# A change to a kernel

A Trainium2 kernel in raw Bass. Each change is traced through the code before it is run; then its result is given, and at the end why.

## The inputs

From the reference program:

~~~python
kernel_name = 'mk_xattn_ffn_d1_seqx_r4_7cec41'
~~~

The reference program's inputs, by name, type and shape:

~~~text
x: float32 [32, 256, 256]
ctx_1024: float32 [32, 77, 256]
mask_BxS2_bk0: bool [32, 77]
L0_xattn_ln_x_g: float32 [256]
L0_xattn_ln_x_b: float32 [256]
L0_xattn_ln_l_g: float32 [256]
L0_xattn_ln_l_b: float32 [256]
L0_xattn_q_gamma: float32 [64]
L0_xattn_k_gamma: float32 [64]
L0_xattn_W_q: float32 [256, 256]
L0_xattn_W_kv: float32 [256, 512]
L0_xattn_W_out: float32 [256, 256]
L0_xattn_b_out: float32 [256]
L0_ffn_gate_weight: float32 [8, 256]
L0_ffn_gate_bias: float32 [8]
L0_ffn_up_weights: float32 [8, 128, 256]
L0_ffn_down_weights: float32 [8, 256, 128]
L0_ffn_shared_up_weight: float32 [512, 256]
L0_ffn_shared_down_weight: float32 [256, 512]
~~~

## The kernel

This version passes the check below. Parts that the changes do not touch are left out, as marked.

~~~python
from contextlib import ExitStack
from itertools import accumulate
import concourse.bass as bass
from concourse import mybir
F32 = mybir.dt.float32
F32R = mybir.dt.float32r
BF16 = mybir.dt.bfloat16
I32 = mybir.dt.int32
U32 = mybir.dt.uint32
U8 = mybir.dt.uint8
ALU = mybir.AluOpType
ACT = mybir.ActivationFunctionType
# ... lines 13 to 15 left out
MASKED = 3.0e38
# ... lines 17 to 24 stand in the diff
    B, S, D = x.shape
    C = ctx_in.shape[1]
    P = 128
    DH = q_gamma.shape[0]
    H = D // DH
    T = S // P
    FT = D // P
    KEYS = S + C
# ... lines 33 to 35 left out
    E = gate_t.shape[1]
# ... lines 37 to 44 left out
    SPARSE = sum(SEGMENTS)
    GROUPS = SPARSE // 2
    ROWS = S
    CAP = max(SEGMENTS) * S
    ends = list(accumulate(SEGMENTS))
    segment_of = [s for s, n in enumerate(SEGMENTS) for _ in range(n)]
    tile_counts = [(n * S * TOP_K + E * (ROWS - 1)) // ROWS for n in SEGMENTS]
    tile_base = [0] + list(accumulate(tile_counts))
    TILES = tile_base[-1]
    NT = max(tile_counts)
    REGION = CAP + ROWS
# ... lines 56 to 77 stand in the diff
    combined = [c for b in range(B) for c in gather_in[b]] + late
    turn = {c: k for k, c in enumerate(combined)}
    assert sorted(combined) == list(range(SPARSE))
    pairs_of = [2 if f < SPARSE else PAIRS for f in range(B)]
    pairs_to = [0] + list(accumulate(pairs_of))
    downs_to = [0] + list(accumulate(1 if f < SPARSE else E + 1 for f in range(B)))
    accs_to = [0] + list(accumulate(1 if f < SPARSE else ACC for f in range(B)))
    def job(f):
        return f // 2 if f < SPARSE else GROUPS + f - SPARSE
    xs = [nc.dram_tensor(f"xs_{i}", (SEG_ROWS, D), F32) for i in range(len(SEGMENTS))]
    ys = [nc.dram_tensor(f"ys_{i}", (tile_counts[i] * ROWS, D), F32) for i in range(len(SEGMENTS))]
# ... lines 89 to 92 left out
    with ExitStack() as stack:
        def sb(name, shape, dt=F32):
            return stack.enter_context(nc.sbuf_tensor(name, shape, dt))
        def sem(name):
            return stack.enter_context(nc.semaphore(name))
        ident = sb("ident", [P, P])
# ... lines 99 to 108 left out
        stage = sb("stage", [P, 8 * 4 * D])
# ... lines 110 to 117 stand in the diff
        x1 = stage[:, 28 * D:32 * D].rearrange("p (r t d) -> p r t d", r=2, t=T)
# ... lines 119 to 205 left out
        place = sb("place", [P, 2 * T, E])
        pick_w = sb("pick_w", [P, GROUPS, 2 * T * TOP_K])
        pick_row = sb("pick_row", [P, 2, 2 * T * TOP_K], U32)
# ... lines 209 to 218 left out
        tile_at = sb("tile_at", [1, TILES], I32)
        pad_at = sb("pad_at", [1, len(SEGMENTS), E], I32)
        tile_e = sb("tile_e", [1, TILES], I32)
# ... lines 222 to 228 stand in the diff
        relu2 = sb("relu2", [P, 2, 2 * S])
        HID_RING = 3
        hid_hi = sb("hid_hi", [P, HID_RING, 2 * S], F32R)
        hid_lo = sb("hid_lo", [P, HID_RING, 2 * S], F32R)
# ... lines 233 to 235 left out
        up_ps = stack.enter_context(nc.psum_tensor("up_ps", [P, 2, 512], F32))
        down_ps = stack.enter_context(nc.psum_tensor("down_ps", [P, 2, 512], F32))
        weights_in, up_in, down_in = sem("weights_in"), sem("up_in"), sem("down_in")
        vectors_in = sem("vectors_in")
        x_loaded, c_loaded, mask_loaded = sem("x_loaded"), sem("c_loaded"), sem("mask_loaded")
# ... lines 241 to 250 stand in the diff
        xt_ps, tile_up_ps, tile_down_ps, place_ps = sem("xt_ps"), sem("tile_up_ps"), sem("tile_down_ps"), sem("place_ps")
        xt_hi_done, xt_lo_done, y_done = sem("xt_hi_done"), sem("xt_lo_done"), sem("y_done")
        tile_relu_done, tile_relu2_done = sem("tile_relu_done"), sem("tile_relu2_done")
        tile_hi_done, tile_lo_done = sem("tile_hi_done"), sem("tile_lo_done")
        sel_done, hot_step, pick_w_done, place_step, pick_row_done = (sem("sel_done"), sem("hot_step"), sem("pick_w_done"),
                                                                      sem("place_step"), sem("pick_row_done"))
        table_step, sum_step, sum_done, row_step = sem("table_step"), sem("sum_step"), sem("sum_done"), sem("row_step")
# ... lines 258 to 286 left out
        TABLE_STEPS = 12
        READ = TOP_K * T * DMA
        SPREAD = 2 * READ
# ... lines 290 to 292 left out
        def tile_segment(n):
            return max(i for i in range(len(SEGMENTS)) if tile_base[i] <= n)
        def placing(b):
            g = (b - 3) // 2
            return g if b % 2 == 1 and 0 <= g < GROUPS else None
# ... lines 298 to 301 left out
        def _(sp):
# ... lines 303 to 310 left out
            def store(f):
                if f < SPARSE:
                    sp.wait_ge(acc_done, accs_to[f + 1])
                    sp.dma_start(base_d[f].rearrange("(t p) d -> p t d", p=P), acc[:]).then_inc(base_stored, DMA)
                else:
                    sp.wait_ge(acc_done, accs_to[f + 1])
                    sp.dma_start(out[f].rearrange("(t p) d -> p t d", p=P), acc[:]).then_inc(stored, DMA)
            def keep_weights():
                sp.wait_ge(w_hi_done, 3)
                sp.wait_ge(w_lo_done, 3)
                for half, (up, down) in enumerate(((up_hi, down_hi), (up_lo, down_lo))):
                    for k in range(FT):
                        cols = slice(half * D + k * P, half * D + (k + 1) * P)
                        sp.dma_start(up_d[:, :, cols].rearrange("e p c -> p e c"),
                                     up[:, k, FS * P:F * P].rearrange("p (e c) -> p e c", e=E).bitcast(F32)
                                     ).then_inc(scratch_in, DMA)
                    sp.dma_start(down_d[:, :, half * D:(half + 1) * D].rearrange("e p n -> p e n"),
                                 down[:, FS:F, :].bitcast(F32)).then_inc(scratch_in, DMA)
            def clear_spare():
# ... lines 330 to 332 left out
                for seg in range(len(SEGMENTS)):
                    for i in range(SPARE):
                        row = E * REGION + i * ROWS
                        sp.dma_start(xs[seg][row:row + ROWS, :].rearrange("(p t) d -> p t d", t=T), zero).then_inc(zero_in, DMA)
            def pad(seg):
                sp.wait_ge(table_step, (seg + 1) * TABLE_STEPS)
                sp.wait_ge(zero_in, (1 + len(SEGMENTS) * SPARE) * DMA)
# ... lines 340 to 382 stand in the diff
                if use > 0:
                    sp.wait_ge(sum_stored[ring], use * DMA)
                sp.dma_start(summed[:, ring, :, :], base_d[c].rearrange("(t p) d -> p t d", p=P)).then_inc(base_in[ring], DMA)
            def store_sum(c):
                ring, use = row_sem(c)
                sp.wait_ge(sum_done, turn[c] + 1)
# ... lines 389 to 397 left out
            def step(b, experts, following):
                if following and b > 0:
# ... lines 400 to 402 left out
                if b == 2:
# ... lines 404 to 419 stand in the diff
                load_base(c)
                store_sum(c)
            store(B - 1)
            sp.wait_ge(stored, (B - SPARSE) * DMA)
            for ring in range(2):
                sp.wait_ge(sum_stored[ring], len(combined[ring::2]) * DMA)
        @block.tensor
        def _(pe):
            def split_product(out_ap, stationary, moving, first, last):
                (s_hi, s_lo), (m_hi, m_lo) = stationary, moving
                nc.tensor.matmul(out_ap, s_hi, m_hi, start=first, stop=False)
                nc.tensor.matmul(out_ap, s_hi, m_lo, start=False, stop=False)
# ... lines 432 to 451 stand in the diff
                    pe.wait_ge(q_lo_done, b)
                for ft in range(FT):
                    up_bank_free(ft)
                    for t in range(T):
                        nc.tensor.transpose(up_ps[:, ft, t * P:(t + 1) * P], x_hat[:, t, ft * P:(ft + 1) * P], ident[:])
                    nc.tensor.transpose(up_ps[:, ft, S:KEYS], c_hat[:, ft * P:(ft + 1) * P],
                                        ident[0:C, 0:C]).then_inc(lnt_ps, 1)
# ... lines 459 to 558 left out
            def project_out(b, t, following):
                if following:
                    pe.wait_ge(ln_full_done, (b + 2) * FT)
                else:
                    up_bank_free(1)
                pe.wait_ge(at_hi_done, b * T + t + 1)
                pe.wait_ge(at_lo_done, b * T + t + 1)
                for k in range(FT):
                    cols = slice(t * P, (t + 1) * P)
                    last = split_product(up_ps[:, 1, t * D:(t + 1) * D], (at_hi[:, k, cols], at_lo[:, k, cols]),
                                         (w_hi[:, k, 3 * D:4 * D], w_lo[:, k, 3 * D:4 * D]), k == 0, k == FT - 1)
                if t == T - 1:
                    last.then_inc(out_ps, 1)
# ... lines 572 to 589 left out
            def up(b, p, first, following=True):
                if first and p == 0:
                    pe.wait_ge(w_lo_done, 3)
                if p == 0:
                    pe.wait_ge(x2_hi_done, (b + 1) * FT)
                    pe.wait_ge(x2_lo_done, (b + 1) * FT)
                    if following:
                        pe.wait_ge(q_lo_done, b + 2)
                up_bank_free(p % 2)
                pairs_read[p % 2] = pairs_to[b] + p + 1
                for j in range(2):
                    for k in range(FT):
                        cols = slice((2 * p + j) * P, (2 * p + j + 1) * P)
                        last = split_product(up_ps[:, p % 2, j * S:(j + 1) * S], (up_hi[:, k, cols], up_lo[:, k, cols]),
                                             (x2_hi[:, k, :], x2_lo[:, k, :]), k == 0, k == FT - 1)
                last.then_inc(up_done, 1)
# ... lines 606 to 609 left out
            def down_shared(b, t):
                if t == 0:
                    pe.wait_ge(hid_hi_done, pairs_to[b] + SP_PAIRS)
                    pe.wait_ge(hid_lo_done, pairs_to[b] + SP_PAIRS)
                    down_bank_free(0)
                for f in range(FS):
                    last = split_product(down_ps[:, 0, t * D:(t + 1) * D], hidden(f, t),
                                         (down_hi[:, f, :], down_lo[:, f, :]), f == 0, f == FS - 1)
                if t == T - 1:
                    last.then_inc(down_done, 1)
                    acc_read[0] = accs_to[b] + 1
# ... lines 621 to 631 left out
            def place_tokens(g):
# ... lines 633 to 636 left out
                for q in range(2 * T):
                    n = 2 * T - q
                    last = nc.tensor.matmul(attn_ps[:, 3, 64 + (q + 1) * E:64 + (2 * T + 1) * E], ones[:],
                                            sel[:, q, :].unsqueeze(1).to_broadcast([P, n, E]),
# ... lines 641 to 665 stand in the diff
                pe.wait_ge(tile_lo_done, n + 1)
                down_bank_free(0)
                for t in range(T):
                    rows = slice(t * P, (t + 1) * P)
# ... lines 670 to 683 stand in the diff
                f, f_first = (b - 1, isinstance(b, int) and b == 1)
                dense = experts and f >= SPARSE
# ... lines 686 to 737 stand in the diff
                transpose_probs(b, 7)
# ... lines 739 to 760 stand in the diff
            pe.wait_ge(w_lo_done, 1)
# ... lines 762 to 766 left out
            up(B - 1, 0, False, False)
            router(B - 1)
# ... lines 769 to 782 left out
        def _(act):
# ... lines 784 to 821 left out
            def softmax(b, u, first):
                act.wait_ge(neg_max_done, b * T + u // H + 1)
                if not first:
                    act.wait_ge(row_inv_done, b * T)
                nc.scalar.activation(masked[:, u, :], masked[:, u, :], ACT.Exp, bias=neg_max[:, u:u + 1],
                                     scale=q_scale[:, u:u + 1], accum_out=row_sum[:, u:u + 1]).then_inc(prob_done, 1)
# ... lines 828 to 839 left out
            def attn_high(b, t, first):
# ... lines 841 to 844 left out
                nc.scalar.activation(at_hi[:, :, cols], attn[:, :, cols], ACT.Copy).then_inc(at_hi_done, 1)
            def x2_high(b, first):
                if not first:
                    act.wait_ge(up_done, pairs_to[b])
                for ft, bank in enumerate((attn_ps[:, 3, 0:S], up_ps[:, 1, 0:S])):
                    act.wait_ge(x2t_ps, b * FT + ft + 1)
                    nc.scalar.activation(x2_hi[:, ft, :], bank, ACT.Copy).then_inc(x2_hi_done, 1)
# ... lines 852 to 858 left out
            def hidden(b, p, first):
                k = pairs_to[b] + p
                act.wait_ge(up_done, k + 1)
                nc.scalar.activation(relu_sb[:, p % 2, :], up_ps[:, p % 2, :], ACT.Relu).then_inc(relu_done, 1)
# ... lines 863 to 865 left out
                    act.wait_ge(hid_lo_done, k - 1)
# ... lines 867 to 896 stand in the diff
                f, f_first = b - 1, isinstance(b, int) and b == 1
                dense = experts and f >= SPARSE
                if first:
# ... lines 900 to 905 stand in the diff
                    act.wait_ge(down_in, DMA)
                    split_hi(2, down_hi[:], down_stage)
                if experts:
# ... lines 909 to 954 stand in the diff
# ... lines 955 to 967 left out
        def _(dve):
# ... lines 969 to 1256 left out
            def find_rows(seg):
# ... lines 1258 to 1260 left out
                for g in range((ends[seg] - SEGMENTS[seg]) // 2, ends[seg] // 2):
# ... lines 1262 to 1266 left out
                    dve.wait_ge(jump_done, seg + 1)
# ... lines 1268 to 1272 left out
                    nc.vector.tensor_tensor(pick_from[:, g, :], row, shift[:], ALU.add).then_inc(pick_from_done, 1)
            def xt_low(n):
                dve.wait_ge(xt_hi_done, n + 1)
                nc.vector.tensor_tensor(xt_lo[:], down_ps[:, 1, :].rearrange("p (k s) -> p k s", k=FT), xt_hi[:],
                                        ALU.subtract).then_inc(xt_lo_done, 1)
            def tile_high(n):
                dve.wait_ge(tile_relu2_done, n + 1)
# ... lines 1280 to 1290 stand in the diff
                g, q = c // 2, c % 2 * T
# ... lines 1292 to 1294 left out
                for j in range(TOP_K):
                    for t in range(T):
                        if j > 0:
                            dve.wait_ge(sum_step, turn[c] * T + t + 1)
                        last = nc.vector.scalar_tensor_tensor(
# ... lines 1300 to 1305 left out
            def hidden_high(b, p):
                dve.wait_ge(relu2_done, pairs_to[b] + p + 1)
                if b <= SPARSE:
                    used = {0: 0, 1: 0, 2: 0, 3: 1, 4: 1, 5: 3}[p]
                else:
                    used = {0: -4, 1: -2, 2: 0, 3: 1, 4: 1, 5: 3}[p]
                if downs_to[b] + used > 0:
                    dve.wait_ge(down_done, downs_to[b] + used)
                nc.vector.tensor_copy(hid_hi[:, p % HID_RING, :], relu2[:, p % 2, :]).then_inc(hid_hi_done, 1)
            def add_shared(b):
                dve.wait_ge(down_done, downs_to[b] + 1)
                if b == 0:
                    dve.wait_ge(zero_in, (1 + len(SEGMENTS) * SPARE) * DMA)
                if b > 0:
                    dve.wait_ge(base_stored, min(b, SPARSE) * DMA)
                if b > SPARSE:
                    dve.wait_ge(stored, (b - SPARSE) * DMA)
                nc.vector.tensor_tensor(acc[:], down_ps[:, 0, :].rearrange("p (t d) -> p t d", d=D), x1[:, b % 2, :, :],
                                        ALU.add).then_inc(acc_done, 1)
# ... lines 1325 to 1333 left out
            def split_lo(dst, src, hi):
                nc.vector.tensor_tensor(dst, src, hi, ALU.subtract).then_inc(w_lo_done, 1)
            def step(b, experts, following):
                first = isinstance(b, int) and b == 0
                f, f_first = b - 1, isinstance(b, int) and b == 1
                dense = experts and f >= SPARSE
                group = experts and not dense and f % 2 == 1
                def high(p):
                    if dense:
                        hidden_high(f, p)
                def add(e):
                    if dense:
                        add_expert(f, e)
                def routing(*levels):
                    if dense or group:
# ... lines 1349 to 1357 stand in the diff
                if first:
                    dve.wait_ge(w_hi_done, 2)
                    split_lo(up_lo[:], up_stage, up_hi[:])
                    dve.wait_ge(w_hi_done, 3)
# ... lines 1362 to 1414 stand in the diff
                    ln_high(b + 1, False)
                if b - 1 in ends:
# ... lines 1417 to 1429 stand in the diff
                if following:
# ... lines 1431 to 1443 stand in the diff
            last.then_inc(head_sel_done, 1)
            for j in range(TOP_K):
# ... lines 1446 to 1484 left out
        def _(pool):
# ... lines 1486 to 1519 left out
            def hidden_low(b, p):
                pool.wait_ge(hid_hi_done, pairs_to[b] + p + 1)
                nc.gpsimd.tensor_tensor(hid_lo[:, p % HID_RING, :], relu2[:, p % 2, :], hid_hi[:, p % HID_RING, :],
                                        ALU.subtract).then_inc(hid_lo_done, 1)
# ... lines 1524 to 1543 stand in the diff
                seg = segment_of[c]
# ... lines 1545 to 1552 stand in the diff
                        pool.indirect_dma_start(yg[:, ring, j, t, :], None, ys[seg][:, :],
                                                bass.IndirectOffsetOnAxis(pick_from[:, g, col:col + 1], 0)
                                                ).then_inc(gathered[ring], DMA)
            def step(b, experts, following):
                first = isinstance(b, int) and b == 0
                f = b - 1
                dense = experts and f >= SPARSE
# ... lines 1560 to 1595 stand in the diff
                rows = slice(h * DH, (h + 1) * DH)
# ... lines 1597 to 1602 left out
            nc.gpsimd.memset(mask_row[:, 0:S], 0.0)
# ... lines 1604 to 1641 left out
def kernel(x, ctx_1024, mask_BxS2_bk0, L0_xattn_ln_x_g, L0_xattn_ln_x_b, L0_xattn_ln_l_g, L0_xattn_ln_l_b,
# ... lines 1643 to 1649 left out
    up, down = np.asarray(L0_ffn_up_weights), np.asarray(L0_ffn_down_weights)
    experts, inner, dim = up.shape
# ... lines 1652 to 1660 left out
    for name, a in zip(_INS, given):
        a = np.ascontiguousarray(a)
        arrays[f"in_{name}"] = a
        args.append(nc.dram_tensor(f"in_{name}", a.shape, mybir.dt.from_np(a.dtype), kind="ExternalInput").ap())
# ... lines 1665 to 1668 left out
~~~

## The check

Each version is built for the chip and then run in the instruction-level simulator with its race detector on. The run must end, and the outputs must be finite and agree with the reference within bounds. A version can fail by a data race, a semaphore race, a deadlock, NaN or inf, wrong values, a read of memory that it has not written, or a refusal by the build. The simulator fills memory that was never written with NaN and refuses most reads of bytes that still belong to an earlier tile.

## Change 1, to the kernel above

~~~diff
--- before.py
+++ after.py
@@ -17,8 +17,9 @@
 ROUTED_SCALE = 2.5
 DMA = 16
 TOP_K = 2
-SEGMENTS = (4, 10, 8, 4)
-SLOT_STEPS = ((6, 16), (16, 24), (24, 28), (28, 30))
+SEGMENTS = (4, 8, 8)
+TILE_SITES = ((59, 131), (131, 203), (203, 256))
+SITES = 9
 GATHERS = 2
 def build(nc, x, ctx_in, mask, g_x, b_x, g_l, b_l, q_gamma, k_gamma, w_q, w_kv, w_out, b_out,
           gate_t, gate_bias, up_t, down_t, out):
@@ -56,22 +57,23 @@
     SPARE = E - 1
     SEG_ROWS = E * REGION + SPARE * ROWS
     assert all(n % 2 == 0 for n in SEGMENTS) and SPARSE < B
-    slots_in = {b: [] for b in range(B)}
-    for seg, (start, stop) in enumerate(SLOT_STEPS):
-        first_tile, m = tile_base[seg], tile_counts[seg]
-        assert start >= ends[seg] + 2
-        for k in range(m + 2):
-            b = start + k * (stop - start) // (m + 2)
-            slots_in[b].append(tuple(first_tile + k - lag if 0 <= k - lag < m else None for lag in (2, 1, 0)))
-    PLACES = (1, 2, 0, 4, 3, 5, 6, 7)
-    def slots_at(b, place):
-        n = len(slots_in[b])
-        places = sorted(PLACES[i % len(PLACES)] for i in range(n))
-        return [slot for slot, at in zip(slots_in[b], places) if at == place]
+    tile_at_site = {(b, s): [] for b in range(B) for s in range(SITES)}
+    last_step = []
+    for seg, (start, stop) in enumerate(TILE_SITES):
+        m = tile_counts[seg]
+        assert start >= SITES * (ends[seg] + 2) + 5 and 2 * m <= stop - start
+        for k in range(m):
+            at = start + k * (stop - start) // m
+            for lag, what in ((4, "down"), (2, "up"), (0, "turn")):
+                tile_at_site[divmod(at + lag, SITES)].append((what, tile_base[seg] + k))
+        last_step.append((at + 4) // SITES)
+    order = {"down": 0, "up": 1, "turn": 2}
+    for pieces in tile_at_site.values():
+        pieces.sort(key=lambda piece: order[piece[0]])
     gather_in, queue = {}, []
     for b in range(B):
-        for seg, (start, stop) in enumerate(SLOT_STEPS):
-            if stop == b:
+        for seg, (start, stop) in enumerate(TILE_SITES):
+            if last_step[seg] + 1 == b:
                 queue += range(ends[seg] - SEGMENTS[seg], ends[seg])
         gather_in[b], queue = queue[:GATHERS], queue[GATHERS:]
     late = queue
@@ -110,8 +112,8 @@
         w_stage = stage[:, 0:8 * D].rearrange("p (k n) -> p k n", k=FT)
         up_stage = stage[:, 8 * D:20 * D].rearrange("p (k n) -> p k n", k=FT)
         down_stage = stage[:, 20 * D:32 * D].rearrange("p (f n) -> p f n", f=F)
-        xg = stage[:, 0:4 * D].rearrange("p (r t d) -> p r t d", r=2, t=T)
-        y_sb = stage[:, 4 * D:8 * D].rearrange("p (r n) -> p r n", r=2)
+        xg = stage[:, 0:6 * D].rearrange("p (r t d) -> p r t d", r=3, t=T)
+        y_sb = stage[:, 6 * D:8 * D].rearrange("p (r n) -> p r n", r=1)
         yg = stage[:, 8 * D:16 * D].rearrange("p (r j t d) -> p r j t d", r=2, j=TOP_K, t=T)
         summed = stage[:, 16 * D:20 * D].rearrange("p (r t d) -> p r t d", r=2, t=T)
         x2_hat = stage[:, 20 * D:28 * D].rearrange("p (r t d) -> p r t d", r=4, t=T)
@@ -222,7 +224,7 @@
         up_w = sb("up_w", [P, 2, 2 * D], F32R)
         down_w = sb("down_w", [P, 3, 2 * D], F32R)
         xt_hi, xt_lo = sb("xt_hi", [P, FT, S], F32R), sb("xt_lo", [P, FT, S], F32R)
-        tile_relu = sb("tile_relu", [P, 2, S])
+        tile_relu = sb("tile_relu", [P, S])
         tile_relu2 = sb("tile_relu2", [P, S])
         tile_hi, tile_lo = sb("tile_hi", [P, S], F32R), sb("tile_lo", [P, S], F32R)
         relu_sb = sb("relu_sb", [P, 2, 2 * S])
@@ -241,10 +243,10 @@
         stored = sem("stored")
         scratch_in, base_stored, scattered = sem("scratch_in"), sem("base_stored"), sem("scattered")
         zero_tile, zero_in, padded = sem("zero_tile"), sem("zero_in"), sem("padded")
-        xg_in = [sem(f"xg_in_{i}") for i in range(2)]
+        xg_in = [sem(f"xg_in_{i}") for i in range(3)]
         up_w_in = [sem(f"up_w_in_{i}") for i in range(2)]
         down_w_in = [sem(f"down_w_in_{i}") for i in range(3)]
-        y_stored = [sem(f"y_stored_{i}") for i in range(2)]
+        y_stored = sem("y_stored")
         base_in = [sem(f"base_in_{i}") for i in range(2)]
         gathered = [sem(f"gathered_{i}") for i in range(2)]
         sum_stored = [sem(f"sum_stored_{i}") for i in range(2)]
@@ -340,43 +342,62 @@
                 for e in range(E):
                     row = sp.value_load(pad_at[0:1, seg, e:e + 1], min_val=0, max_val=SEG_ROWS - ROWS)
                     sp.dma_start(xs[seg][bass.ds(row, ROWS), :], zero_d[:, :]).then_inc(padded, DMA)
-            def load_tile(n):
-                seg = tile_segment(n)
-                if n == tile_base[seg]:
-                    sp.wait_ge(table_step, (seg + 1) * TABLE_STEPS)
-                    sp.wait_ge(scattered, ends[seg] // 2 * SPREAD)
-                    sp.wait_ge(scratch_in, 6 * DMA)
-                    sp.wait_ge(padded, (seg + 1) * E * DMA)
+            def load_rows(n):
                 row = sp.value_load(tile_at[0:1, n:n + 1], min_val=0, max_val=SEG_ROWS - ROWS)
+                if n >= 3:
+                    sp.wait_ge(xt_ps, n - 2)
+                sp.dma_start(xg[:, n % 3, :, :],
+                             xs[tile_segment(n)][bass.ds(row, ROWS), :].rearrange("(p t) d -> p t d", t=T)
+                             ).then_inc(xg_in[n % 3], DMA)
+            def load_up(n):
                 expert = sp.value_load(tile_e[0:1, n:n + 1], min_val=0, max_val=E - 1)
-                if n >= 2:
-                    sp.wait_ge(xt_ps, n - 1)
-                sp.dma_start(xg[:, n % 2, :, :], xs[seg][bass.ds(row, ROWS), :].rearrange("(p t) d -> p t d", t=T)
-                             ).then_inc(xg_in[n % 2], DMA)
                 if n >= 2:
                     sp.wait_ge(tile_up_ps, n - 1)
                 sp.dma_start(up_w[:, n % 2, :].bitcast(F32), up_d[bass.ds(expert, 1), :, :].rearrange("a p n -> (a p) n")
                              ).then_inc(up_w_in[n % 2], DMA)
+            def load_down(n):
+                expert = sp.value_load(tile_e[0:1, n:n + 1], min_val=0, max_val=E - 1)
                 if n >= 3:
                     sp.wait_ge(tile_down_ps, n - 2)
                 sp.dma_start(down_w[:, n % 3, :].bitcast(F32),
                              down_d[bass.ds(expert, 1), :, :].rearrange("a p n -> (a p) n")
                              ).then_inc(down_w_in[n % 3], DMA)
+            def begin_segment(seg):
+                n = tile_base[seg]
+                sp.wait_ge(table_step, (seg + 1) * TABLE_STEPS)
+                sp.wait_ge(scattered, ends[seg] // 2 * SPREAD)
+                sp.wait_ge(scratch_in, 6 * DMA)
+                sp.wait_ge(padded, (seg + 1) * E * DMA)
+                load_rows(n)
+                load_up(n)
+                load_rows(n + 1)
+                load_down(n)
+                load_up(n + 1)
+                load_rows(n + 2)
+                load_down(n + 1)
+                load_down(n + 2)
             def store_tile(n):
                 seg = tile_segment(n)
                 row = (n - tile_base[seg]) * ROWS
                 sp.wait_ge(y_done, n + 1)
-                sp.dma_start(ys[seg][row:row + ROWS, :].rearrange("(p t) d -> p (t d)", t=T), y_sb[:, n % 2, :]
-                             ).then_inc(y_stored[n % 2], DMA)
-            def tiles(b, lo, hi):
-                for at in range(lo, hi):
-                    for d, u, n in slots_at(b, at):
-                        if n is not None and n in tile_base:
-                            load_tile(n)
-                        if n is not None and n + 1 not in tile_base:
-                            load_tile(n + 1)
-                        if d is not None:
-                            store_tile(d)
+                sp.dma_start(ys[seg][row:row + ROWS, :].rearrange("(p t) d -> p (t d)", t=T), y_sb[:, 0, :]
+                             ).then_inc(y_stored, DMA)
+            def following_tile(n, ahead):
+                return n + ahead < TILES and tile_segment(n + ahead) == tile_segment(n)
+            def tiles(b, site):
+                for seg, (start, stop) in enumerate(TILE_SITES):
+                    if divmod(start - 2, SITES) == (b, site):
+                        begin_segment(seg)
+                for what, n in tile_at_site[b, site]:
+                    if what == "down":
+                        store_tile(n)
+                        if following_tile(n, 3):
+                            load_down(n + 3)
+                    elif what == "up":
+                        if following_tile(n, 2):
+                            load_up(n + 2)
+                    elif following_tile(n, 3):
+                        load_rows(n + 3)
             def load_base(c):
                 ring, use = row_sem(c)
                 sp.wait_ge(base_stored, (c + 1) * DMA)
@@ -404,16 +425,21 @@
                     keep_weights()
                 if b - 2 in ends:
                     pad(ends.index(b - 2))
-                tiles(b, 0, 4)
+                if b - 2 >= SPARSE:
+                    store(b - 2)
+                for site in range(4):
+                    tiles(b, site)
+                if experts and b - 1 < SPARSE:
+                    store(b - 1)
                 if b > 0:
                     for c in gather_in[b - 1]:
                         store_sum(c)
                 for c in gather_in[b]:
                     load_base(c)
-                tiles(b, 4, 8)
-                if experts:
-                    store(b - 1)
+                for site in range(4, SITES):
+                    tiles(b, site)
             steps(step)
+            store(B - 2)
             for c in gather_in[B - 1]:
                 store_sum(c)
             for c in late:
@@ -432,20 +458,19 @@
                 return nc.tensor.matmul(out_ap, s_lo, m_hi, start=False, stop=last)
             acc_read = [0, 0]
             pairs_read = [0, 0]
-            tiles_read = [0, 0]
-            issued = {"xt": 0, "y": 0}
+            issued = {"turn": 0, "up": 0, "down": 0}
             def up_bank_free(bank):
                 if pairs_read[bank]:
                     pe.wait_ge(relu_done, pairs_read[bank])
-                if tiles_read[bank]:
-                    pe.wait_ge(tile_relu_done, tiles_read[bank])
             def down_bank_free(bank):
                 if acc_read[bank]:
                     pe.wait_ge(acc_done, acc_read[bank])
-                if bank == 0 and issued["y"]:
-                    pe.wait_ge(y_done, issued["y"])
-                if bank == 1 and issued["xt"]:
-                    pe.wait_ge(xt_lo_done, issued["xt"])
+                if bank == 0 and issued["down"]:
+                    pe.wait_ge(y_done, issued["down"])
+                if bank == 1 and issued["turn"]:
+                    pe.wait_ge(xt_lo_done, issued["turn"])
+                if bank == 1 and issued["up"]:
+                    pe.wait_ge(tile_relu_done, issued["up"])
             def transpose_ln(b, experts):
                 pe.wait_ge(x_hat_done, b + 1)
                 if not (isinstance(b, int) and b == 0) and not experts:
@@ -641,25 +666,25 @@
                                             start=False, stop=q == 2 * T - 1)
                 last.then_inc(place_ps, 1)
             def tile_transpose(n):
-                pe.wait_ge(xg_in[n % 2], (n // 2 + 1) * DMA)
+                pe.wait_ge(xg_in[n % 3], (n // 3 + 1) * DMA)
                 down_bank_free(1)
                 for k in range(FT):
                     for t in range(T):
                         last = nc.tensor.transpose(down_ps[:, 1, k * S + t * P:k * S + (t + 1) * P],
-                                                   xg[:, n % 2, t, k * P:(k + 1) * P], ident[:])
+                                                   xg[:, n % 3, t, k * P:(k + 1) * P], ident[:])
                 last.then_inc(xt_ps, 1)
-                issued["xt"] = n + 1
+                issued["turn"] = n + 1
             def tile_up(n):
                 pe.wait_ge(up_w_in[n % 2], (n // 2 + 1) * DMA)
                 pe.wait_ge(xt_hi_done, n + 1)
                 pe.wait_ge(xt_lo_done, n + 1)
-                up_bank_free(n % 2)
+                down_bank_free(1)
                 for k in range(FT):
-                    last = split_product(up_ps[:, n % 2, 0:S],
+                    last = split_product(down_ps[:, 1, 0:S],
                                          (up_w[:, n % 2, k * P:(k + 1) * P], up_w[:, n % 2, D + k * P:D + (k + 1) * P]),
                                          (xt_hi[:, k, :], xt_lo[:, k, :]), k == 0, k == FT - 1)
                 last.then_inc(tile_up_ps, 1)
-                tiles_read[n % 2] = n + 1
+                issued["up"] = n + 1
             def tile_down(n):
                 pe.wait_ge(down_w_in[n % 3], (n // 3 + 1) * DMA)
                 pe.wait_ge(tile_hi_done, n + 1)
@@ -670,14 +695,14 @@
                     last = split_product(down_ps[:, 0, t * D:(t + 1) * D], (tile_hi[:, rows], tile_lo[:, rows]),
                                          (down_w[:, n % 3, 0:D], down_w[:, n % 3, D:2 * D]), True, True)
                 last.then_inc(tile_down_ps, 1)
-                issued["y"] = n + 1
-            def tiles(b, at):
-                for d, u, n in slots_at(b, at):
-                    if d is not None:
-                        tile_down(d)
-                    if u is not None:
-                        tile_up(u)
-                    if n is not None:
+                issued["down"] = n + 1
+            def tiles(b, site):
+                for what, n in tile_at_site[b, site]:
+                    if what == "down":
+                        tile_down(n)
+                    elif what == "up":
+                        tile_up(n)
+                    else:
                         tile_transpose(n)
             def step(b, experts, following):
                 first = isinstance(b, int) and b == 0
@@ -686,52 +711,54 @@
                 transpose_k(b)
                 sum_q_squares(b, first)
                 if experts:
+                    tiles(b, 0)
                     up(f, 0, f_first)
-                    up(f, 1, f_first)
                     if placing(b) is not None:
                         place_tokens(placing(b))
                     router(f)
                 score_pair(b, 0, experts)
+                if experts:
+                    up(f, 1, f_first)
+                score_pair(b, 1, experts)
+                tiles(b, 1)
                 if dense:
                     up(f, 2, False)
-                tiles(b, 0)
-                score_pair(b, 1, experts)
-                tiles(b, 1)
                 score_pair(b, 2, experts)
                 if dense:
                     down_shared(f, 0)
                     down_shared(f, 1)
+                score_pair(b, 3, experts)
                 tiles(b, 2)
-                score_pair(b, 3, experts)
-                tiles(b, 3)
                 transpose_probs(b, 0)
                 if dense:
                     up(f, 3, False)
                 transpose_probs(b, 1)
-                tiles(b, 4)
                 if dense:
                     down_expert(f, 0)
                 transpose_probs(b, 2)
+                tiles(b, 3)
                 if dense:
                     up(f, 4, False)
                 probs_times_v(b, 0)
                 transpose_probs(b, 3)
-                tiles(b, 5)
                 if dense:
                     down_expert(f, 1)
+                elif experts:
+                    down_shared(f, 0)
+                    down_shared(f, 1)
                 transpose_probs(b, 4)
                 if dense:
                     down_expert(f, 2)
                 probs_times_v(b, 1)
-                tiles(b, 6)
+                tiles(b, 4)
                 transpose_probs(b, 5)
                 if dense:
                     up(f, 5, False)
                     down_expert(f, 3)
-                tiles(b, 7)
                 if following:
                     transpose_ln(b + 1, experts)
                 probs_times_v(b, 2)
+                tiles(b, 5)
                 transpose_probs(b, 6)
                 if dense:
                     down_expert(f, 4)
@@ -739,22 +766,21 @@
                 if dense:
                     down_expert(f, 5)
                 spread_inverse(b, following)
+                tiles(b, 6)
                 probs_times_v(b, 3)
                 if following:
                     project_kv(b + 1, 1)
                 project_out(b, 0, following)
+                project_out(b, 1, following)
+                tiles(b, 7)
                 if following:
                     project_kv(b + 1, 2)
-                project_out(b, 1, following)
-                if following:
                     project_kv(b + 1, 0)
                     project_q(b + 1)
+                tiles(b, 8)
                 if dense:
                     down_expert(f, 6)
                     down_expert(f, 7)
-                elif experts:
-                    down_shared(f, 0)
-                    down_shared(f, 1)
                 transpose_x2(b)
             pe.wait_ge(consts, 1)
             transpose_ln(0, False)
@@ -867,30 +893,32 @@
                 nc.scalar.activation(relu2[:, p % 2, :], relu_sb[:, p % 2, :], ACT.Square).then_inc(relu2_done, 1)
             def y_out(n):
                 act.wait_ge(tile_down_ps, n + 1)
-                if n >= 2:
-                    act.wait_ge(y_stored[n % 2], n // 2 * DMA)
-                nc.scalar.activation(y_sb[:, n % 2, :], down_ps[:, 0, :], ACT.Copy).then_inc(y_done, 1)
+                if n >= 1:
+                    act.wait_ge(y_stored, n * DMA)
+                nc.scalar.activation(y_sb[:, 0, :], down_ps[:, 0, :], ACT.Copy).then_inc(y_done, 1)
             def tile_hidden(n):
                 act.wait_ge(tile_up_ps, n + 1)
-                nc.scalar.activation(tile_relu[:, n % 2, :], up_ps[:, n % 2, 0:S], ACT.Relu).then_inc(tile_relu_done, 1)
+                if n > 0:
+                    act.wait_ge(tile_relu2_done, n)
+                nc.scalar.activation(tile_relu[:], down_ps[:, 1, 0:S], ACT.Relu).then_inc(tile_relu_done, 1)
                 act.wait_ge(tile_relu_done, n + 1)
                 if n > 0:
                     act.wait_ge(tile_hi_done, n)
                     act.wait_ge(tile_lo_done, n)
-                nc.scalar.activation(tile_relu2[:], tile_relu[:, n % 2, :], ACT.Square).then_inc(tile_relu2_done, 1)
+                nc.scalar.activation(tile_relu2[:], tile_relu[:], ACT.Square).then_inc(tile_relu2_done, 1)
             def xt_high(n):
                 act.wait_ge(xt_ps, n + 1)
                 if n > 0:
                     act.wait_ge(tile_up_ps, n)
                 nc.scalar.activation(xt_hi[:], down_ps[:, 1, :].rearrange("p (k s) -> p k s", k=FT),
                                      ACT.Copy).then_inc(xt_hi_done, 1)
-            def tiles(b, at):
-                for d, u, n in slots_at(b, at):
-                    if d is not None:
-                        y_out(d)
-                    if u is not None:
-                        tile_hidden(u)
-                    if n is not None:
+            def tiles(b, site):
+                for what, n in tile_at_site[b, site]:
+                    if what == "down":
+                        y_out(n)
+                    elif what == "up":
+                        tile_hidden(n)
+                    else:
                         xt_high(n)
             def step(b, experts, following):
                 first = isinstance(b, int) and b == 0
@@ -900,6 +928,7 @@
                     act.wait_ge(up_in, DMA)
                     split_hi(1, up_hi[:], up_stage)
                 k_high(b, first)
+                tiles(b, 0)
                 if experts:
                     hidden(f, 0, f_first)
                 if first:
@@ -909,46 +938,48 @@
                     hidden(f, 1, f_first)
                 if experts and (dense or f % 2 == 1):
                     router_exp(f)
+                tiles(b, 1)
                 if dense:
                     hidden(f, 2, False)
-                tiles(b, 0)
-                for u in range(4):
-                    softmax(b, u, first)
-                tiles(b, 1)
+                softmax(b, 0, first)
+                softmax(b, 1, first)
                 tiles(b, 2)
-                tiles(b, 3)
+                softmax(b, 2, first)
                 pt_out(b, 0, first)
+                softmax(b, 3, first)
                 if dense:
                     hidden(f, 3, False)
                 pt_out(b, 1, first)
+                tiles(b, 3)
                 softmax(b, 4, first)
-                tiles(b, 4)
                 pt_out(b, 2, first)
                 softmax(b, 5, first)
                 if dense:
                     hidden(f, 4, False)
                 pt_out(b, 3, first)
-                tiles(b, 5)
                 softmax(b, 6, first)
                 pt_out(b, 4, first)
+                tiles(b, 4)
                 softmax(b, 7, first)
-                tiles(b, 6)
                 pt_out(b, 5, first)
                 if dense:
                     hidden(f, 5, False)
-                tiles(b, 7)
                 if following:
                     ln_full(b + 1, False)
+                tiles(b, 5)
                 pt_out(b, 6, first)
                 pt_out(b, 7, first)
                 inverse_out(b, first)
+                tiles(b, 6)
                 attn_high(b, 0, first)
                 attn_high(b, 1, first)
+                tiles(b, 7)
                 if following:
                     for part in range(2):
                         k_squares(b + 1, part, False)
                         v_out(b + 1, part, False)
                     q_out(b + 1, False)
+                tiles(b, 8)
                 x2_high(b, first)
             act.wait_ge(weights_in, 4 * DMA)
             nc.scalar.activation(gate_parts[:, :, 0:E], gate_stage[:], ACT.Copy)
@@ -1280,11 +1311,11 @@
                 if n > 0:
                     dve.wait_ge(tile_down_ps, n)
                 nc.vector.tensor_copy(tile_hi[:], tile_relu2[:]).then_inc(tile_hi_done, 1)
-            def tiles(b, at):
-                for d, u, n in slots_at(b, at):
-                    if u is not None:
-                        tile_high(u)
-                    if n is not None:
+            def tiles(b, site):
+                for what, n in tile_at_site[b, site]:
+                    if what == "up":
+                        tile_high(n)
+                    elif what == "turn":
                         xt_low(n)
             def combine(c):
                 ring, use = row_sem(c)
@@ -1349,9 +1380,9 @@
                         route(f, *levels)
                 k_low(b, 0)
                 k_low(b, 1)
+                tiles(b, 0)
                 if experts:
                     hidden_high(f, 0)
-                    hidden_high(f, 1)
                     route(f, 0)
                 if placing(b) is not None:
                     place_rows(placing(b))
@@ -1362,53 +1393,55 @@
                     split_lo(down_lo[:], down_stage, down_hi[:])
                 mask_scores(b, 0, first)
                 mask_scores(b, 1, first)
-                routing(1, 2, 3, 4, 5, 6)
+                if experts:
+                    hidden_high(f, 1)
                 mask_scores(b, 2, first)
                 mask_scores(b, 3, first)
-                routing(7)
                 negate_max(b, 0)
-                tiles(b, 0)
-                routing(8)
                 tiles(b, 1)
+                routing(1, 2, 3, 4)
                 high(2)
-                routing(9, 10)
                 mask_scores(b, 4, first)
                 mask_scores(b, 5, first)
                 if dense:
                     add_shared(f)
-                tiles(b, 2)
-                routing(11, 12)
-                routing(13)
+                routing(5, 6)
                 mask_scores(b, 6, first)
                 mask_scores(b, 7, first)
-                routing(14)
                 negate_max(b, 1)
-                tiles(b, 3)
-                if b > 0:
-                    for c in gather_in[b - 1]:
-                        combine(c)
-                routing(15, 16)
+                tiles(b, 2)
+                routing(7, 8, 9, 10)
                 if following:
                     layer_norm1(b + 1, False)
-                routing(17)
-                tiles(b, 4)
+                routing(11, 12, 13)
+                if not dense:
+                    tiles(b, 3)
                 high(3)
-                routing(18)
+                routing(14, 15, 16, 17, 18)
+                if experts and not dense:
+                    add_shared(f)
                 if group:
                     choose(f // 2)
                 invert_sums(b, 0)
                 add(0)
+                if dense:
+                    tiles(b, 3)
                 widen_inverse(b, 0, first)
                 if following:
                     normalize1(b + 1, False)
-                tiles(b, 5)
+                if not dense:
+                    tiles(b, 4)
                 add(1)
                 high(4)
                 add(2)
-                tiles(b, 6)
+                if dense:
+                    tiles(b, 4)
+                if b > 0:
+                    for c in gather_in[b - 1]:
+                        combine(c)
                 high(5)
                 add(3)
-                tiles(b, 7)
+                tiles(b, 5)
                 invert_sums(b, 1)
                 widen_inverse(b, 1, first)
                 if following:
@@ -1417,13 +1450,15 @@
                     tile_table(ends.index(b - 1))
                     find_rows(ends.index(b - 1))
                 add(4)
+                add(5)
+                tiles(b, 6)
                 attn_out(b, first)
-                add(5)
                 attn_low(b, 0)
                 attn_low(b, 1)
                 if following:
                     k_norms(b + 1, 0, False)
                 layer_norm2(b, first)
+                tiles(b, 7)
                 if following:
                     k_norms(b + 1, 1, False)
                 normalize2(b, first)
@@ -1431,13 +1466,12 @@
                     k_normalize(b + 1, 0, False)
                     k_normalize(b + 1, 1, False)
                     q_low(b + 1)
+                tiles(b, 8)
                 x2_low(b)
                 add(6)
                 if following:
                     q_norms(b + 1, False)
                 add(7)
-                if experts and not dense:
-                    add_shared(f)
             for h in range(2):
                 for block_head in range(2):
                     last = nc.vector.memset(head_sel[h * DH:(h + 1) * DH, block_head:block_head + 1], float(h == block_head))
@@ -1524,20 +1558,20 @@
             def tile_low(n):
                 pool.wait_ge(tile_hi_done, n + 1)
                 nc.gpsimd.tensor_tensor(tile_lo[:], tile_relu2[:], tile_hi[:], ALU.subtract).then_inc(tile_lo_done, 1)
-            def tiles(b, at):
-                for d, u, n in slots_at(b, at):
-                    if u is not None:
-                        tile_low(u)
-            def scatter(g):
-                pool.wait_ge(pick_row_done, g + 1)
-                if g > 0:
-                    pool.wait_ge(scattered, g * SPREAD)
-                for q in range(2 * T):
-                    for j in range(TOP_K):
-                        col = q * TOP_K + j
-                        pool.indirect_dma_start(xs[segment_of[2 * g]][:, :],
-                                                bass.IndirectOffsetOnAxis(pick_row[:, g % 2, col:col + 1], 0),
-                                                x2_hat[:, (2 * g + q // T) % 4, q % T, :], None).then_inc(scattered, DMA)
+            def tiles(b, site):
+                for what, n in tile_at_site[b, site]:
+                    if what == "up":
+                        tile_low(n)
+            def scatter(g, q):
+                if q == 0:
+                    pool.wait_ge(pick_row_done, g + 1)
+                    if g > 0:
+                        pool.wait_ge(scattered, g * SPREAD)
+                for j in range(TOP_K):
+                    col = q * TOP_K + j
+                    pool.indirect_dma_start(xs[segment_of[2 * g]][:, :],
+                                            bass.IndirectOffsetOnAxis(pick_row[:, g % 2, col:col + 1], 0),
+                                            x2_hat[:, (2 * g + q // T) % 4, q % T, :], None).then_inc(scattered, DMA)
             def gather(c):
                 ring, use = row_sem(c)
                 g, q = c // 2, c % 2 * T
@@ -1545,8 +1579,7 @@
                 if use > 0:
                     pool.wait_ge(sum_done, turn[c] - 1)
                 pool.wait_ge(pick_from_done, g + 1)
-                for i in range(2):
-                    pool.wait_ge(y_stored[i], (tile_base[seg + 1] + 1 - i) // 2 * DMA)
+                pool.wait_ge(y_stored, tile_base[seg + 1] * DMA)
                 for j in range(TOP_K):
                     for t in range(T):
                         col = (q + t) * TOP_K + j
@@ -1560,36 +1593,43 @@
                 def low(p):
                     if dense:
                         hidden_low(f, p)
+                def scatter_part(q):
+                    if placing(b) is not None:
+                        scatter(placing(b), q)
                 q_scales(b, first)
+                tiles(b, 0)
+                if experts:
+                    hidden_low(f, 0)
                 residual(b, first)
                 if experts:
-                    hidden_low(f, 0)
                     hidden_low(f, 1)
-                if placing(b) is not None:
-                    scatter(placing(b))
-                tiles(b, 0)
+                scatter_part(0)
+                low(2)
                 tiles(b, 1)
-                low(2)
                 tiles(b, 2)
-                tiles(b, 3)
+                scatter_part(1)
                 if following:
                     rstd_first(b + 1, False)
+                tiles(b, 3)
+                low(3)
+                scatter_part(2)
+                low(4)
                 tiles(b, 4)
-                low(3)
+                low(5)
                 tiles(b, 5)
-                low(4)
-                tiles(b, 6)
-                low(5)
-                tiles(b, 7)
                 if following:
                     ln_low(b + 1)
+                scatter_part(3)
                 for c in gather_in[b]:
                     gather(c)
+                tiles(b, 6)
                 if following:
                     k_scales(b + 1, 0, False)
+                tiles(b, 7)
                 rstd_second(b, first)
                 if following:
                     k_scales(b + 1, 1, False)
+                tiles(b, 8)
             for dst, src in ((ln_g[:, 0, :], g_l), (ln_g[:, 1, :], g_x), (ln_b[:, 0, :], b_l), (ln_b[:, 1, :], b_x)):
                 pool.dma_start(dst, src).then_inc(vectors_in, DMA)
             for h in range(2):
~~~

### Trace

1. Inventory, in diff order.
- Constants: three segments (4, 8, 8); `SLOT_STEPS` becomes `TILE_SITES`, 9 sites a step.
- Schedule: `tile_at_site`, `last_step`, a new `gather_in`.
- Stage: `xg` takes three slots (0:6D), `y_sb` one (6D:8D). `tile_relu` has one slot.
- Semaphores: three `xg_in`, one `y_stored`.
- SP: loads split into rows, up and down, with `begin_segment`; `store` moves.
- PE: `tile_up` moves from `up_ps` to `down_ps` bank 1; new waits and a new step order.
- ACT, DVE, Pool: new waits and step orders; `scatter` is split by q.

2. Sizes. `stage` has 32D columns and `down_stage` holds F·D = 12D, so F = 12. `down_ps[:, 0, t*D:...]` in 512 columns and `ident` transposes fit D = 256, T = 2, S = 256, E = 8. Tile counts are (2048+2040)//256 = 15 and (4096+2040)//256 = 23, twice. `tile_base` is 0, 15, 38, 61. The assert needs starts 9·6+5 = 59, 9·14+5 = 131, 9·22+5 = 203, all exact; 2m is 30, 46, 46 against 72, 72, 53. It holds.

3. Sites. Segment 0's last turn is 59+67 = 126, down at 130 = (14,4). Segment 1's are 199 and 203 = (22,5). Segment 2's are 253 and 257 = (28,5). Gathers start at steps 15, 23 and 29. Minimum spacing is 2, so up(n) is never later than turn(n+1), and down(n) never later than up(n+1); ties sort down, up, turn. The single `xt_hi` and `tile_hi` buffers follow that order.

4. Does the ring of three in `xg` hold? `load_rows(n)` waits `xt_ps >= n-2`, the transpose of n-3. PE waits `(n // 3 + 1) * DMA` on its slot's semaphore, so one DMA per semaphore is in flight. Tile 0 has 16, tile 30 has 176, tile 60 has 336. The start loads n to n+2 and `following_tile(n, 3)` supplies the rest once each. The up ring (2) and down ring (3) match in the same way.

5. Is `y_sb` safe in one slot? `y_out(n)` waits `y_stored >= n*DMA`, and `store_tile(n)` waits `y_done >= n+1`, so stores are serial. The gather waits 15·16 = 240 for segment 0; only complete stores can make that value. The Trainium skill's warning, in its DMA page, about two in-flight DMAs sharing one semaphore does not bite.

6. `down_ps` bank 1 now takes the xt transpose and the up product. `tile_up` calls `down_bank_free(1)`, which waits `xt_lo_done`; `xt_low` itself waits `xt_hi_done`, so ACT and DVE have both left. The next user waits `tile_relu_done`, and dense experts use `acc_done`. The Trainium skill's PSUM page makes a same-bank, same-quadrant overlap of two engines an error; these waits serialize each reader and writer. The product's first matmul has `start` true, and no open group shares the bank.

7. `tile_relu[:]`: Relu(n) waits `tile_relu2_done >= n`, completion of the previous Square. Square(n) waits `tile_relu_done` n+1 and both consumers of `tile_relu2`. `xt_high(n)` waits `tile_up_ps >= n`. `tile_high(n)` waits `tile_down_ps >= n`, and Pool follows through `tile_hi_done`. No overwrite.

8. Can `begin_segment` stall SP for ever? Segment 1 starts at 129 = (14,3). `load_down(17)` waits 15 down products; down(14) is at (14,4). Its weights were requested at down(11), and tile 13's store was at (13,8). SP is not needed in between. Segment 2 starts at 201 = (22,3); `load_down(40)` waits for down(37) at (22,5). `store(20)` was issued at the top of step 22, so `add_shared(21)` has its `stored` 16. `store_tile(36)` was at site 200. PE therefore reaches site 203. This closes.

9. SP also blocks in `store(b-1)` and `store_sum` between sites 3 and 4. Sparse `add_shared` sits before DVE site 4; `combine` sits after site 4. Work at site 4 needs `load_up` from at least four sites earlier and a y store from at least two earlier, so both were issued. Gather in step b waits `sum_done` from combines that precede DVE site 5. No cycle.

10. Dense order around site 3. PE has `down_expert(f, 0)` then `tiles(b, 3)`, whose bank wait may need `add(0)`; DVE runs `add(0)` before site 3 in dense steps. Before it, `high(3)` needs ACT `hidden(3)`, ahead of ACT site 3. Pool has site 3 before `low(3)`; `add(0)` needs only pair 2, made by the earlier `low(2)`. Expert 2 needs `low(3)`, which follows Pool site 3 and precedes DVE `add(2)`.

11. Later sites. PE experts 1 and 2 precede site 4, and so do DVE adds 1 and 2. Expert 3 precedes site 5 on both. Experts 4 and 5 precede site 6, and `add(5)` was moved ahead of DVE site 6. Pool `low(4)` and `low(5)` precede sites 4 and 5. At site 1 Pool runs `low(2)` first; its producer needs DVE site 1, and that needs only an older `tile_lo`.

12. Site 7: DVE `k_norms(b+1, 0)` precedes DVE site 7, while ACT `k_squares` follows ACT site 7. Does ACT site 7 need DVE site 7? `tile_hidden(n)` asks for tile n-1's high part, at least two sites old, and `xt_high` asks only for PE work. PE's second `project_out` needs `attn_low(b, 1)`, before `k_norms`. No cycle appears. The operand waits of `project_kv` are left out.

13. Sparse shared path. `down_shared` needs hidden pairs 0 and 1, which DVE and Pool make early. `add_shared(f)` follows DVE site 3, and PE reaches `down_shared` after site 3. ACT's softmax calls need `negate_max(b, 0)` or, from u = 4, `negate_max(b, 1)`, both earlier on DVE. `base_stored` for f-1 was issued in the previous step.

14. Dense stores: step b issues `store(b-2)`, and `add_shared(b-1)` waits b-1-SPARSE stores, ending at b-2. After the steps `store(B - 2)` precedes every tail wait, and `store(B - 1)` follows. Count B-SPARSE is preserved.

15. `scatter(g, q)` keeps the 2·T·TOP_K transfers, hence `SPREAD`, and its last part runs in the same step. The wait guarding `x2_hat` reuse is left out. Segment 0 needs g = 0 and 1, finished by step 5, before site (6,3).

16. Moved `up(f, 1)` now follows `score_pair(b, 0)`, while ACT's `router_exp` follows `hidden(f, 1)`. A cycle would need `score_pair(b, 0)` to wait on the router's exponent; that body is left out, so this stays open without evidence.

17. Operands are legal: ACT reads fp32 PSUM, Pool touches only SBUF, and each product stays in one bank. SBUF shrinks. The riskiest new access is the up product in `down_ps` bank 1, closed by `pe.wait_ge(tile_relu_done, issued["up"])` with the `xt_lo_done` wait. The remaining doubt is the reordered work against unprinted waits. The printed lines forecast a pass.

Verdict before the run: it passes the check (chance of passing: 76 in 100).

### Result

The version passed the check.

## Why change 1 passed

A near version deadlocked:

~~~text
DeadlockException: Deadlock detected!
simulate(): machine quiescent with 10 timeline(s) still parked — deadlock:
  Core 0: ACT waits for PE, PE waits for DVE, DVE waits for SP, SP waits for ACT.
  Core 0: ACT is stuck at I-18125 (EventSemaphore, just before kernel.py:898): tile_down_ps (Sem131) is 36 and must be >= 37. PE I-10631 (Matmult, kernel.py:458) would add 1, but comes 6 instructions after I-10625, where PE is stuck; 24 more instructions would add to it.
[cut]
~~~

From that version to this one:

~~~diff
--- before.py
+++ after.py
@@ -426,10 +426,10 @@
                 if b - 2 in ends:
                     pad(ends.index(b - 2))
+                if b - 2 >= SPARSE:
+                    store(b - 2)
                 for site in range(4):
                     tiles(b, site)
                 if experts and b - 1 < SPARSE:
                     store(b - 1)
-                if b - 2 >= SPARSE:
-                    store(b - 2)
                 if b > 0:
                     for c in gather_in[b - 1]:
@@ -440,4 +440,5 @@
                     tiles(b, site)
             steps(step)
+            store(B - 2)
             for c in gather_in[B - 1]:
                 store_sum(c)
@@ -445,5 +446,4 @@
                 load_base(c)
                 store_sum(c)
-            store(B - 2)
             store(B - 1)
             sp.wait_ge(stored, (B - SPARSE) * DMA)
~~~

The riskiest place is SP's order at the top of a dense step. In step 22 `add_shared(21)` waits `stored >= 16`, the completion of `store(20)`. In DVE's step order it stands before `tiles(b, 2)`. PE's `tile_down(36)` is at site 200 = (22,2) and calls `down_bank_free(0)`, which waits `acc_done` for that add. ACT's `y_out(36)` waits for the product, and SP's `store_tile(36)` waits `y_done >= 37`.

The passing version has `store(b - 2)` ahead of `for site in range(4)`, so `store(20)` is issued before `store_tile(36)` can block SP. It needs only the adds of row 20, made in the earlier step.

The near version had it after those sites. SP then waits for ACT, ACT for PE, PE for DVE, and DVE for the store SP has not issued: the message's cycle. "`tile_down_ps` (Sem131) is 36 and must be >= 37" is `y_out(36)`. PE stopped 6 instructions before the incrementing matmul, likely at the bank-0 `acc_done` wait, and the 24 further increments are tiles 37 to 60. The message does not print DVE's and SP's instructions, so those two are likely, from the code. The deciding rule comes from the code: each queue's waits block what follows, so a store another engine needs must precede a wait that depends on it.

On a chip. No chip run of this version is shown, and a pass in the simulator leaves that open.

The trace in hindsight. The forecast was right. Step 8 decided it: `store(20)` at the top of step 22 gives `add_shared(21)` its 16 before `store_tile(36)`, and step 14 keeps the tail count. Step 8 argued this under its question about `begin_segment`, while step 17 named the up product in `down_ps` bank 1 as the riskiest access; the near version stopped one site before `begin_segment`, at tile 36. The pass settles the open doubts of steps 12, 15, 16 and 17 for the simulator only. Those steps rested on left-out bodies: `project_kv`, the guard on `x2_hat` and the score and router waits. Step 2 inferred D, T, S and E from shapes.

To carry over. When stores and tile work are reordered on one DMA-issuing queue, follow each blocking wait there through the other engines and check that none needs a store issued later on the same queue.
